# A change to a kernel

A Trainium2 kernel in Tile for eight cores. Each change is traced through the code before it is run; then its result is given, and at the end why.

## The inputs

From the reference program:

~~~python
kernel_name = 'mk_adaln_d1_jaxref_r4_0c9ad8'
~~~

The reference program's inputs, by name, type and shape, before any split over the cores:

~~~text
L0_attn_X_embed: bfloat16 [2, 4096, 256]
L0_attn_Wq: bfloat16 [256, 256]
L0_attn_bq: bfloat16 [256]
L0_attn_Wk: bfloat16 [256, 256]
L0_attn_bk: bfloat16 [256]
L0_attn_Wv: bfloat16 [256, 256]
L0_attn_bv: bfloat16 [256]
L0_attn_Wo: bfloat16 [256, 256]
L0_attn_bo: bfloat16 [256]
L0_ffn_Wg: bfloat16 [256, 8]
L0_ffn_bg: bfloat16 [8]
L0_ffn_W1: bfloat16 [8, 256, 512]
L0_ffn_b1: bfloat16 [8, 512]
L0_ffn_W2: bfloat16 [8, 512, 256]
L0_ffn_b2: bfloat16 [8, 256]
L0_ffn_gamma: bfloat16 [256]
L0_ffn_beta: bfloat16 [256]
L0_c: bfloat16 [2, 256]
L0_wmod: bfloat16 [256, 1536]
~~~

## The kernel

This version passes the check below.

~~~python
import math
import concourse.bass as bass
import concourse.tile as tile
from concourse import mybir
from concourse.masks import make_identity
F32 = mybir.dt.float32
BF16 = mybir.dt.bfloat16
I16 = mybir.dt.int16
ALU = mybir.AluOpType
ACTF = mybir.ActivationFunctionType
AX = mybir.AxisListType
PSUM = bass.MemoryType.PSUM
P = 128
D = 256
NB = 4
BT = 256
NG = 16
NE = 8
FF = 512
SCALE = 1.0 / 256.0
SHIFT = 40.0
LOG2E = 1.4426950408889634
QMUL = SCALE * 128.0 * LOG2E
ESC = math.log(2.0) / 128.0
SLOTS = (3, 2)
EXP_A = 0.33188182
EXP_B = 0.66855135 / 0.33188182
YBIAS = 128.0 * (127.0 + math.log2(EXP_A))
LN_EPS = 1e-5
ORDERED = {mybir.EngineType.PE, mybir.EngineType.DVE, mybir.EngineType.Activation, mybir.EngineType.Pool}
GROUPS = [list(range(8))]
def input_shard_spec():
    return {
        "L0_attn_X_embed": ("core_a", ("core_b", "hbm"), None),
        "L0_c": ("core_a", None),
    }
def kernel(tc: tile.TileContext, ins: dict, outs: list) -> None:
    nc = tc.nc
    with (
        tc.tile_pool(name="const", bufs=1) as cp,
        tc.tile_pool(name="blk", bufs=2) as bp,
        tc.tile_pool(name="ework", bufs=4) as ep,
        tc.tile_pool(name="work", bufs=1) as wp,
        tc.tile_pool(name="small", bufs=4) as sp,
        tc.tile_pool(name="dram", bufs=2, space=bass.MemoryType.DRAM) as dp,
        tc.tile_pool(name="psS", bufs=1, space=PSUM) as psS,
        tc.tile_pool(name="psR", bufs=1, space=PSUM) as psR,
        tc.tile_pool(name="psM", bufs=2, space=PSUM) as psM,
        nc.allow_low_precision("bf16 operands"),
        nc.allow_non_contiguous_dma("small parameter loads"),
    ):
        _body(tc, nc, ins, outs, cp, bp, ep, wp, sp, dp, psS, psR, psM)
def _body(tc, nc, ins, outs, cp, bp, ep, wp, sp, dp, psS, psR, psM):
    X = ins["L0_attn_X_embed"]
    state = {"alone": True, "n": 0}
    def view(t, shape):
        v = t[0 : shape[0], 0 : math.prod(shape[1:])]
        return v if len(shape) == 2 else v.rearrange("p (a b) -> p a b", a=shape[1])
    def score_tile():
        n = SLOTS[state["n"] % 2]
        state["n"] += 1
        return psS.tile([P, n * 512], F32, name=f"sc{n}", tag=f"sc{n}"), n
    def unit():
        return psM.tile([P, 512], F32, name="unit", tag="unit")
    def mps(shape, dt=F32):
        t = unit()[:]
        return view(t if dt == F32 else t.bitcast(dt), shape)
    x_sb = cp.tile([P, 8, D], BF16, name="x_sb")
    xv = X.rearrange("a (t p) d -> p (a t) d", p=P)
    c_col = cp.tile([P, 2], BF16, name="c_col")
    nc.scalar.dma_start(out=c_col[:], in_=ins["L0_c"].rearrange("o (k p) -> p (o k)", p=P))
    nc.sync.dma_start(out=x_sb[:, 0:2], in_=xv[:, 0:2])
    wmod = cp.tile([P, 2, 6 * D], BF16, name="wmod")
    wmv = ins["L0_wmod"].rearrange("(k p) m -> p k m", p=P)
    nc.scalar.dma_start(out=wmod[:, :, 0 : 2 * D], in_=wmv[:, :, 0 : 2 * D])
    def load_w(name, m, eng):
        t = cp.tile([P, 2, m], BF16, name=name)
        eng.dma_start(out=t[:], in_=ins[name].rearrange("(k p) m -> p k m", p=P))
        return t
    def load_col(name, eng):
        t = cp.tile([P, 2], BF16, name=name + "_col")
        eng.dma_start(out=t[:], in_=ins[name].rearrange("(k p) -> p k", p=P))
        f = cp.tile([P, 2], F32, name=name + "_f")
        nc.scalar.copy(f[:], t[:])
        return f
    wk = load_w("L0_attn_Wk", D, nc.sync)
    wq = load_w("L0_attn_Wq", D, nc.sync)
    bk_f = load_col("L0_attn_bk", nc.sync)
    bq_f = load_col("L0_attn_bq", nc.scalar)
    bv_f = load_col("L0_attn_bv", nc.sync)
    wv = load_w("L0_attn_Wv", D, nc.scalar)
    nc.scalar.dma_start(out=wmod[:, :, 2 * D :], in_=wmv[:, :, 2 * D :])
    mhalf = cp.tile([P, 2], F32, name="mhalf")
    nc.gpsimd.memset(mhalf[:], -0.5)
    ident = cp.tile([P, P], BF16, name="ident")
    make_identity(nc, ident[:])
    ones_rf = cp.tile([1, P], F32, name="ones_rf")
    nc.vector.memset(ones_rf[:], 1.0)
    qTs = [cp.tile([P, 8, BT], BF16, name=f"qT{i}") for i in range(2)]
    kTs = [cp.tile([P, NG, BT], BF16, name=f"kT{i}") for i in range(2)]
    nc.vector.memset(kTs[0][:], 0.0)
    nc.vector.memset(qTs[0][:], 0.0)
    wz = [cp.tile([P, 48], BF16, name=f"wz{i}") for i in range(4)]
    identf = cp.tile([P, P], F32, name="identf")
    gsum = cp.tile([P, 8], BF16, name="gsum")
    def more_constants():
        nc.gpsimd.tensor_copy(identf[:], ident[:])
        nc.vector.tensor_reduce(gsum[:], ident[:].rearrange("p (g x) -> p g x", x=16), AX.X, ALU.add)
        for t in wz:
            nc.gpsimd.memset(t[:], 0.0)
    s_col = cp.tile([P, 2], BF16, name="s_col")
    th = sp.tile([P, 2], F32, name="th")
    nc.scalar.activation(th[:], c_col[:], ACTF.Tanh, scale=0.5)
    nc.vector.tensor_scalar(th[:], th[:], 1.0, 0.5, ALU.add, ALU.mult)
    nc.vector.tensor_tensor(s_col[:], th[:], c_col[:], ALU.mult)
    def mod_cols(p0, name):
        t = cp.tile([P, 2, 2], F32, name=name)
        mp = mps([P, 2, 2])
        for n in range(2):
            for m in range(2):
                for k in range(2):
                    o = (p0 + n) * D + m * P
                    nc.tensor.matmul(
                        mp[:, n, m : m + 1], lhsT=wmod[:, k, o : o + P], rhs=s_col[:, k : k + 1],
                        start=k == 0, stop=k == 1,
                    )
        nc.vector.tensor_copy(t[:, 0], mp[:, 0])
        nc.vector.tensor_scalar(t[:, 1], mp[:, 1], 1.0, None, ALU.add)
        return t[:, 0], t[:, 1]
    sa, ca = mod_cols(0, "mod_a")
    late = {}
    def prep():
        kT0 = kTs[0]
        w1 = cp.tile([P, NE, 2, FF], BF16, name="w1")
        w2 = cp.tile([P, NE, 4, D], BF16, name="w2")
        w1v = ins["L0_ffn_W1"].rearrange("e (k p) f -> p e k f", p=P)
        w2v = ins["L0_ffn_W2"].rearrange("e (k p) d -> p e k d", p=P)
        wo = load_w("L0_attn_Wo", D, nc.sync)
        def bcast_row(name, n):
            t = cp.tile([P, n], BF16, name=name + "_bc")
            nc.gpsimd.dma_start(out=t[:], in_=ins[name][:].partition_broadcast(P))
            return t
        bo_bc = bcast_row("L0_attn_bo", D)
        bg_bc = bcast_row("L0_ffn_bg", NE)
        gam_bc = bcast_row("L0_ffn_gamma", D)
        bet_bc = bcast_row("L0_ffn_beta", D)
        yield 0
        late["wg"] = load_w("L0_ffn_Wg", NE, nc.sync)
        b2 = cp.tile([NE, D], BF16, name="b2")
        nc.sync.dma_start(out=b2[:], in_=ins["L0_ffn_b2"][:])
        b1_ld = cp.tile([NE, FF], BF16, name="b1_ld")
        nc.sync.dma_start(out=b1_ld[:], in_=ins["L0_ffn_b1"][:])
        nc.sync.dma_start(out=x_sb[:, 2:8], in_=xv[:, 2:8])
        for e in range(0, NE, 2):
            nc.gpsimd.tensor_copy(w1[:, e, 0, 0:1], kT0[:, NG - 1, 0:1])
            nc.gpsimd.tensor_copy(w2[:, e, 0, 0:1], kT0[:, NG - 1, 0:1])
            nc.sync.dma_start(out=w1[:, e : e + 2], in_=w1v[:, e : e + 2])
            nc.sync.dma_start(out=w2[:, e : e + 2], in_=w2v[:, e : e + 2])
        nc.gpsimd.memset(kTs[1][:], 0.0)
        nc.gpsimd.memset(qTs[1][:], 0.0)
        yield 0
        late["sb"], late["cb"] = mod_cols(3, "mod_b")
        yield 0
        gab = cp.tile([P, 2, D], F32, name="gab")
        gp = mps([P, 2, D])
        for n, part in enumerate((2, 5)):
            for k in range(2):
                nc.tensor.matmul(
                    gp[:, n], lhsT=s_col[:, k : k + 1].to_broadcast([P, P]),
                    rhs=wmod[:, k, part * D : (part + 1) * D], start=k == 0, stop=k == 1,
                )
        nc.vector.tensor_copy(gab[:], gp)
        yield 0
        gmag = wp.tile([P, 2, D], F32, name="gmag", bufs=1)
        gsgn = wp.tile([P, 2, D], F32, name="gsgn", bufs=1)
        nc.vector.tensor_scalar(gsgn[:], gab[:], 0.0, 2.0, ALU.is_ge, ALU.mult)
        nc.vector.tensor_scalar(gsgn[:], gsgn[:], -1.0, None, ALU.add)
        nc.vector.scalar_tensor_tensor(gmag[:], gab[:], -1.0, gab[:], ALU.mult, ALU.max)
        nc.vector.scalar_tensor_tensor(gab[:], gmag[:], 0.25, gsgn[:], ALU.max, ALU.mult)
        wo_g = cp.tile([P, 2, D], BF16, name="wo_g")
        for k in range(2):
            nc.gpsimd.tensor_tensor(wo_g[:, k], wo[:, k], gab[:, 0], ALU.mult)
        gbo = cp.tile([P, D], F32, name="gbo")
        nc.gpsimd.tensor_tensor(gbo[:], bo_bc[:], gab[:, 0], ALU.mult)
        ggam = cp.tile([P, D], F32, name="ggam")
        nc.gpsimd.tensor_tensor(ggam[:], gam_bc[:], gab[:, 1], ALU.mult)
        gbet = cp.tile([P, D], F32, name="gbet")
        nc.gpsimd.tensor_tensor(gbet[:], bet_bc[:], gab[:, 1], ALU.mult)
        bg_f = cp.tile([P, NE], F32, name="bg_f")
        nc.gpsimd.tensor_copy(bg_f[:], bg_bc[:])
        b1c = cp.tile([P, 4, NE], F32, name="b1c")
        late.update(w1=w1, w2=w2, b2=b2, wo_g=wo_g, gbo=gbo, ggam=ggam, gbet=gbet, bg_f=bg_f, b1c=b1c)
        yield 0
        tp = mps([P, 4, NE], BF16)
        for ft in range(4):
            nc.tensor.transpose(tp[:, ft], b1_ld[:, ft * P : (ft + 1) * P], ident[0:NE, 0:NE])
        nc.vector.tensor_copy(b1c[:], tp)
        yield 0
    def ln_stats(srcs, n2):
        mv = sp.tile([P, 2, 2], F32, name="mv" + n2)
        for t in range(2):
            st = sp.tile([P, 6], F32, name="st" + n2)
            nc.vector.bn_stats(st[:], srcs[t])
            nc.vector.bn_aggr(mv[:, t], st[:])
        rs = sp.tile([P, 2], F32, name="rs" + n2)
        ve = sp.tile([P, 2], F32, name="ve" + n2)
        nc.vector.tensor_scalar(ve[:], mv[:, :, 1], LN_EPS, None, ALU.add)
        nc.gpsimd.tensor_tensor(rs[:], ve[:], mhalf[:], ALU.pow)
        return mv, rs
    def to_feature_major(dst, src, sc, sh):
        tp = mps([P, 4, P], BF16)
        for k in range(2):
            for t in range(2):
                nc.tensor.transpose(tp[:, 2 * k + t], src[:, t, k * P : (k + 1) * P], ident[:])
        yield 1
        for k in range(2):
            src_k = tp[:, 2 * k : 2 * k + 2].rearrange("p a b -> p (a b)")
            if state["alone"] and k:
                nc.scalar.activation(dst[:, k], src_k, ACTF.Identity, bias=sh[:, k : k + 1], scale=sc[:, k : k + 1])
            else:
                nc.vector.tensor_scalar(dst[:, k], src_k, sc[:, k : k + 1], sh[:, k : k + 1], ALU.mult, ALU.add)
        yield 2
    blocks = [dict() for _ in range(NB)]
    def proj(j):
        b = blocks[j]
        xs = [x_sb[:, 2 * j + t] for t in range(2)]
        mv, rs = ln_stats(xs, "1")
        if j == 0:
            more_constants()
        yield 2
        yield 2
        xh = wp.tile([P, 2, D], BF16, name="xh")
        for t in range(2):
            nc.vector.tensor_scalar(xh[:, t], xs[t], mv[:, t, 0:1], rs[:, t : t + 1], ALU.subtract, ALU.mult)
        yield 2
        hT = bp.tile([P, 2, BT], BF16, name="hT")
        yield from to_feature_major(hT, xh, ca, sa)
        def project(wt, evac):
            pp = mps([P, 2, BT])
            for m in range(2):
                for k in range(2):
                    nc.tensor.matmul(pp[:, m], lhsT=wt[:, k, m * P : (m + 1) * P], rhs=hT[:, k], start=k == 0, stop=k == 1)
            yield 1
            for m in range(2):
                evac(m, pp[:, m])
            yield 0
        kT, qT = kTs[j % 2], qTs[j % 2]
        kd = dp.tile([P, 2, BT], BF16, name="kd")
        qd = dp.tile([P, 2, BT], BF16, name="qd")
        kn = wp.tile([P, 2, BT], BF16, name="kn", bufs=1)
        qn = wp.tile([P, 2, BT], BF16, name="qn", bufs=1)
        ksq = wp.tile([P, 2, BT], BF16, name="ksq", bufs=1)
        qsq = wp.tile([P, 2, BT], BF16, name="qsq", bufs=1)
        def evac_k(m, ps):
            if state["alone"] and m:
                nc.scalar.activation(kn[:, m], ps, ACTF.Identity, bias=bk_f[:, m : m + 1], scale=1.0)
            else:
                nc.vector.tensor_scalar(kn[:, m], ps, bk_f[:, m : m + 1], None, ALU.add)
            nc.sync.dma_start(out=kd[:, m], in_=kn[:, m])
        def evac_q(m, ps):
            nc.vector.tensor_scalar(qn[:, m], ps, bq_f[:, m : m + 1], QMUL, ALU.add, ALU.mult)
            (nc.scalar if state["alone"] else nc.sync).dma_start(out=qd[:, m], in_=qn[:, m])
        yield from project(wk, evac_k)
        yield from project(wq, evac_q)
        kdv = kd[:].rearrange("(g x) m l -> x m g l", x=16)
        qdv = qd[:].rearrange("(g x) m l -> x m g l", x=16)
        for i in range(2):
            for m in range(2):
                nc.sync.dma_start(out=kT[64 * i : 64 * i + 16, m * 8 : m * 8 + 8], in_=kdv[:, m])
            (nc.scalar if state["alone"] else nc.sync).dma_start(out=qT[64 * i : 64 * i + 16], in_=qdv[:, i])
        def norms():
            nc.vector.tensor_tensor(qsq[:], qn[:], qn[:], ALU.mult)
            nc.vector.tensor_tensor(ksq[:], kn[:], kn[:], ALU.mult)
            yield 2
            npm = mps([P, 64])
            for w, sq in enumerate((qsq, ksq)):
                for t in range(2):
                    for m in range(2):
                        o = w * 32 + t * 16 + m * 8
                        nc.tensor.matmul(npm[:, o : o + 8], lhsT=sq[:, m, t * P : (t + 1) * P], rhs=gsum[:], start=True, stop=True)
            yield 1
            qmx = sp.tile([P, 1], F32, name="qmx")
            nc.vector.tensor_reduce(qmx[:], npm[:, 0:32], AX.X, ALU.max)
            nb = bp.tile([P, 2 * NG], F32, name="nb")
            nc.vector.tensor_scalar(nb[:], npm[:, 32:64], -0.5 * ESC * QMUL, SHIFT, ALU.mult, ALU.add)
            yield 2
            qt = mps([1, P])
            nc.tensor.transpose(qt, qmx[:], identf[:])
            yield 1
            q1 = sp.tile([1, 1], F32, name="q1")
            nc.vector.tensor_reduce(q1[:], qt, AX.X, ALU.max)
            yield 2
            qb = mps([P, 1])
            nc.tensor.matmul(qb, lhsT=ones_rf[:], rhs=q1[:], start=True, stop=True)
            yield 1
            qbs = sp.tile([P, 1], F32, name="qbs")
            nc.vector.tensor_scalar(qbs[:], qb, -0.5 * ESC / QMUL, None, ALU.mult)
            nc.vector.tensor_scalar(nb[:], nb[:], qbs[:], None, ALU.add)
            nbd = bp.tile([P, 2 * NG], F32, name="nbd")
            nc.vector.tensor_scalar(nbd[:], nb[:], 1.0 / ESC, YBIAS, ALU.mult, ALU.add)
            b["nb"], b["nbd"], b["kT"], b["qT"] = nb, nbd, kT, qT
            yield 0
        def evac_v(m, ps):
            nc.vector.tensor_scalar(vT[:, m], ps, bv_f[:, m : m + 1], None, ALU.add)
        vT = bp.tile([P, 2, BT], BF16, name="vT")
        b["vT"] = vT
        if state["alone"]:
            yield from norms()
            yield from project(wv, evac_v)
        else:
            yield from project(wv, evac_v)
            yield from norms()
    def attn(j, side):
        b = blocks[j]
        qT, kT, nb = b["qT"], b["kT"], b["nb"]
        R = psR.tile([P, 2, BT], F32, name="R")
        b["R"] = R
        zall = bp.tile([P, 32], F32, name="zall")
        b["zall"] = zall
        nbd = b["nbd"]
        st = {"live": [iter(g) for g in side], "held": None}
        def advance(g):
            r = next(g, None)
            if r is None:
                st["live"].remove(g)
            st["held"] = g if r == 1 else None
            return r
        def step():
            late_one = None
            if st["held"] is not None:
                g = st["held"]
                if advance(g) == 2:
                    late_one = g
            for g in st["live"]:
                if g is not late_one:
                    if advance(g) is not None:
                        return
        def flush():
            if st["held"] is not None:
                advance(st["held"])
        def rsum(bt, E, n):
            w = wz[bt % 4]
            par, cbk = divmod(n, 2)
            for q in range(4):
                g = cbk * 8 + q * 2 + par
                i, s, o = g // 8, (g % 8) // 2, g % 2
                col = (s * 2 + i) * 512 + o * 256
                lo = 16 - 16 * par
                nc.tensor.matmul(
                    R[32 * q : 32 * q + 32, cbk], lhsT=w[:, lo : lo + 32], rhs=E[:, col : col + 256],
                    start=(bt == 0 and par == 0), stop=(bt == 31 and par == 1),
                    tile_position=(0, 32 * q), skip_group_check=True,
                )
        def score(dst, bt, p):
            half, g = divmod(bt, NG)
            s, i = divmod(p, 2)
            nc.tensor.matmul(
                dst, lhsT=kT[64 * i : 64 * i + 64, g, half * P : (half + 1) * P],
                rhs=qT[64 * i : 64 * i + 64, 2 * s : 2 * s + 2].rearrange("p a b -> p (a b)"),
                start=True, stop=True, tile_position=(64 * i, 0),
            )
        pend = []
        ready = []
        def take_z(ent):
            bt, E, zp, nz = ent[:4]
            if len(ent) > 4:
                p0, pw, w2 = ent[4:]
                nc.vector.scalar_tensor_tensor(
                    E[:, p0 * 512 :], w2, EXP_B, pw.bitcast(BF16), ALU.add, ALU.mult, accum_out=zp[:, nz : nz + 1],
                )
                nz += 1
            yield
            nc.vector.tensor_reduce(zall[:, bt : bt + 1], zp[:, 0:nz], AX.X, ALU.add)
            yield
            nc.vector.reciprocal(wz[bt % 4][:, 16:32], zall[:, bt : bt + 1].to_broadcast([P, 16]))
            ready.append((bt, E))
        def pick(bt, age):
            if pend and (pend[0][0] <= bt - age or len(pend[0]) == 4 and pend[0][0] < bt):
                return take_z(pend.pop(0))
            return iter(())
        def quarters(n):
            for _ in range(n):
                if not due:
                    return
                rsum(*due[0], rq[0])
                rq[0] += 1
                if rq[0] == 4:
                    rq[0] = 0
                    due.pop(0)
        pend = []
        ready, aged, due, rq = [], [], [], [0]
        def work(bt, E, zp, nz, p0):
            n = 8 - p0
            yi = None
            if n:
                flush()
                yi = ep.tile([P, 1536], I16, name="yi", bufs=1)
            def power(k):
                du = unit()
                score(du[:], bt, p0 + k)
                nc.vector.tensor_scalar(yi[:, k * 512 : (k + 1) * 512], du[:], nbd[:, bt : bt + 1], 0.0, ALU.add, ALU.max)
            ent = (bt, E, zp, nz)
            for c in range(nz):
                here = range(n)[2 * c : 2 * c + 2]
                for k in here:
                    power(k)
                quarters(2)
                z = pick(bt, 2)
                next(z, None)
                next(z, None)
                if here and here[-1] == n - 1:
                    um = ep.tile([P, 1536], I16, name="um", bufs=2)
                    pw = ep.tile([P, 1536], I16, name="pw", bufs=3)
                    w2 = ep.tile([P, 1536], F32, name="w2", bufs=2)
                    w = n * 512
                    nc.vector.tensor_scalar(um[:, :w], yi[:, :w], 127, 0x3F80, ALU.bitwise_and, ALU.bitwise_or)
                    uf = um[:, :w].bitcast(BF16)
                    nc.gpsimd.tensor_tensor(w2[:, :w], uf, uf, ALU.mult)
                    next(z, None)
                    nc.vector.tensor_scalar(pw[:, :w], yi[:, :w], 0x7F80, None, ALU.bitwise_and)
                    ent += (p0, pw[:, :w], w2[:, :w])
                if n < 3 and not here:
                    step()
                    bal[1] += 850
                for _ in z:
                    pass
                if c == nz - 1:
                    pend.append(ent)
                yield
        bal = [0.0, 0.0]
        job = iter(())
        for bt in range(32):
            E = ep.tile([P, 4096], BF16, name="E", bufs=6)
            zp = sp.tile([P, 4], F32, name="zp", bufs=8)
            nz = 2 if bal[1] <= bal[0] else 3
            total = sum(SLOTS[(state["n"] + c) % 2] for c in range(nz))
            p0 = 0
            for c in range(nz):
                sc, n = score_tile()
                for u in range(n):
                    score(sc[:, u * 512 : (u + 1) * 512], bt, p0 + u)
                nc.scalar.activation(
                    E[:, p0 * 512 : (p0 + n) * 512], sc[:], ACTF.Exp,
                    bias=nb[:, bt : bt + 1], scale=ESC, accum_out=zp[:, c : c + 1],
                )
                p0 += n
                bal[0] += 427 * n + 236
                next(job, None)
                if c == 0:
                    due += aged
                    aged[:] = ready
                    ready.clear()
                    job = work(bt, E, zp, nz, total)
            bal[1] += 240 + 1560 * (8 - total)
        for _ in job:
            pass
        while pend:
            for _ in pick(99, 1):
                pass
        due += aged + ready
        quarters(99)
        n_left = 0
        while st["live"]:
            step()
            n_left += 1
        print("left", j, n_left, bal)
    def post(j, alone):
        b = blocks[j]
        w1, w2, b1c = late["w1"], late["w2"], late["b1c"]
        oT = wp.tile([P, 2, BT], BF16, name="oT")
        nc.vector.tensor_tensor(oT[:], b["R"][:], b["vT"][:], ALU.mult)
        xb = wp.tile([P, 2, D], F32, name="xb", bufs=1)
        for t in range(2):
            nc.gpsimd.tensor_tensor(xb[:, t], x_sb[:, 2 * j + t], late["gbo"][:], ALU.add)
        yield 2
        x1 = wp.tile([P, 2, D], F32, name="x1", bufs=1)
        ap = mps([P, 2, D])
        for t in range(2):
            for k in range(2):
                nc.tensor.matmul(ap[:, t], lhsT=oT[:, k, t * P : (t + 1) * P], rhs=late["wo_g"][:, k], start=k == 0, stop=k == 1)
        yield 1
        nc.vector.tensor_tensor(x1[:], ap, xb[:], ALU.add)
        yield 0
        mv, rs = ln_stats([x1[:, 0], x1[:, 1]], "2")
        yield 2
        yield 2
        xh = wp.tile([P, 2, D], BF16, name="xh2")
        for t in range(2):
            nc.vector.tensor_scalar(xh[:, t], x1[:, t], mv[:, t, 0:1], rs[:, t : t + 1], ALU.subtract, ALU.mult)
        yield 2
        h2 = wp.tile([P, 2, BT], BF16, name="h2")
        yield from to_feature_major(h2, xh, late["cb"], late["sb"])
        xg = wp.tile([P, 2, D], F32, name="xg", bufs=1)
        for t in range(2):
            nc.gpsimd.tensor_tensor(xg[:, t], x1[:, t], late["gbet"][:], ALU.add)
        yield 0
        gates = wp.tile([P, 2, NE], F32, name="gates")
        gatb = wp.tile([P, 2, NE], BF16, name="gatb")
        lp = mps([P, 2, NE])
        for t in range(2):
            for k in range(2):
                nc.tensor.matmul(lp[:, t], lhsT=h2[:, k, t * P : (t + 1) * P], rhs=late["wg"][:, k], start=k == 0, stop=k == 1)
        yield 1
        lg = sp.tile([P, 2, NE], F32, name="lg")
        nc.vector.tensor_tensor(lg[:], lp, late["bg_f"][:].rearrange("p (a e) -> p a e", a=1).to_broadcast([P, 2, NE]), ALU.add)
        m8 = sp.tile([P, 2, 8], F32, name="m8")
        lm = sp.tile([P, 2, NE + 1], F32, name="lm")
        for t in range(2):
            nc.vector.max(m8[:, t], lg[:, t])
        for t in range(2):
            nc.vector.tensor_scalar(lm[:, t, 0:NE], lg[:, t], m8[:, t, 0:1], None, ALU.subtract)
        nc.vector.tensor_tensor(lm[:, :, NE], m8[:, :, 1], m8[:, :, 0], ALU.subtract)
        nc.vector.memset(m8[:, :, 2:8], 3e38)
        yield 2
        ex = sp.tile([P, 2, NE + 1], F32, name="ex")
        nc.scalar.activation(ex[:], lm[:], ACTF.Exp)
        rep = sp.tile([P, 2, NE], F32, name="rep")
        for t in range(2):
            nc.vector.match_replace(rep[:, t], m8[:, t], lg[:, t], 3e38)
        nc.vector.tensor_tensor(rep[:], rep[:], lg[:], ALU.not_equal)
        yield 2
        rd = sp.tile([P, 2], F32, name="rd")
        nc.vector.tensor_scalar(rd[:], ex[:, :, NE], 1.0, None, ALU.add)
        nc.vector.reciprocal(rd[:], rd[:])
        for t in range(2):
            nc.vector.scalar_tensor_tensor(gates[:, t], ex[:, t, 0:NE], rd[:, t : t + 1], rep[:, t], ALU.mult, ALU.mult)
        nc.vector.tensor_copy(gatb[:], gates[:])
        yield 2
        y = wp.tile([P, 2, D], F32, name="y", bufs=1)
        def y_start():
            gT = wp.tile([NE, 2, P], BF16, name="gT")
            tp = mps([NE, 2, P], BF16)
            for t in range(2):
                nc.tensor.transpose(tp[:, t], gatb[:, t], ident[:])
            yield 1
            nc.vector.tensor_copy(gT[:], tp)
            yield 2
            yp = mps([P, 2, D])
            for t in range(2):
                nc.tensor.matmul(yp[:, t], lhsT=gT[:, t], rhs=late["b2"][:], start=True, stop=False, skip_group_check=True)
                for k in range(2):
                    nc.tensor.matmul(
                        yp[:, t, k * P : (k + 1) * P], lhsT=h2[:, k, t * P : (t + 1) * P], rhs=ident[:],
                        start=False, stop=True, skip_group_check=True,
                    )
            yield 1
            nc.vector.tensor_copy(y[:], yp)
            yield 0
        if not alone:
            yield from y_start()
        def up(h1, hp, e, f0):
            for a in range(2):
                for k in range(2):
                    o = (f0 + a) * P
                    nc.tensor.matmul(hp[:, a], lhsT=w1[:, e, k, o : o + P], rhs=h2[:, k], start=k == 0, stop=k == 1)
            yield 1
            for a in range(2):
                ft = f0 + a
                if alone and a:
                    nc.scalar.activation(h1[:, ft], hp[:, a], ACTF.Relu, bias=b1c[:, ft, e : e + 1], scale=1.0)
                else:
                    nc.vector.tensor_scalar(h1[:, ft], hp[:, a], b1c[:, ft, e : e + 1], 0.0, ALU.add, ALU.max)
        def down(yp, h1, e):
            for t in range(2):
                for ft in range(4):
                    nc.tensor.matmul(yp[:, t], lhsT=h1[:, ft, t * P : (t + 1) * P], rhs=w2[:, e, ft], start=ft == 0, stop=ft == 3)
            yield 1
            for t in range(2):
                nc.vector.scalar_tensor_tensor(y[:, t], yp[:, t], gates[:, t, e : e + 1], y[:, t], ALU.mult, ALU.add)
        def part(sc, n):
            return sc[:, n * 512 : (n + 1) * 512].rearrange("p (a b) -> p a b", a=2)
        pend = None
        for e in range(NE):
            h1 = wp.tile([P, 4, BT], BF16, name="h1", bufs=3)
            if alone:
                sc, _ = score_tile()
                for n in range(2):
                    yield from up(h1, part(sc, n), e, 2 * n)
                if e == 0:
                    yield from y_start()
                if pend is not None:
                    yield from down(*pend)
                pend = (unit()[:].rearrange("p (a b) -> p a b", a=2), h1, e)
            else:
                for n in range(2):
                    yield from up(h1, mps([P, 2, BT]), e, 2 * n)
                    yield 0
                if pend is not None:
                    yield from down(mps([P, 2, D]), *pend)
                    yield 0
                pend = (h1, e)
        if alone:
            yield from down(*pend)
        else:
            yield from down(mps([P, 2, D]), *pend)
            yield 0
        mv, rs = ln_stats([y[:, 0], y[:, 1]], "3")
        yield 2
        yield 2
        o = wp.tile([P, 2, D], BF16, name="o")
        for t in range(2):
            nc.vector.tensor_scalar(y[:, t], y[:, t], mv[:, t, 0:1], rs[:, t : t + 1], ALU.subtract, ALU.mult)
            e = nc.vector if alone else nc.gpsimd
            e.tensor_tensor(y[:, t], y[:, t], late["ggam"][:], ALU.mult)
            e.tensor_tensor(o[:, t], y[:, t], xg[:, t], ALU.add)
        yield 0
        every = bp.tile([P, 8, 2 * D], BF16, name="every", bufs=1)
        with tc.collective(replica_groups=GROUPS, shared_outs=[every[:]], sems=1) as cc:
            (recv,) = cc.sems
            inc = cc.remote_dma_broadcast_einops(
                every[:], o[:].rearrange("p t d -> p (t d)"), remote_sem=recv, repeat="R p f -> S p R f"
            )
            cc.wait_inc(recv, inc, acquire=[every[:]])
        out = outs[0].rearrange("n l d -> (n l) d").rearrange("(r j t p) d -> j p r t d", r=8, j=NB, t=2)
        for t in range(2):
            nc.sync.dma_start(out=out[j][:, :, t], in_=every[:].rearrange("p r (t d) -> p r t d", t=2)[:, :, t])
        yield 0
    def chain(*gens):
        for g in gens:
            yield from g
    for _ in proj(0):
        pass
    state["alone"] = False
    for j in range(NB):
        gens = [proj(j + 1)] if j + 1 < NB else []
        if j == 0:
            gens = [chain(prep(), *gens)]
        else:
            gens.append(post(j - 1, False))
        with tc.manual_schedule(engines=ORDERED):
            attn(j, gens)
    state["alone"] = True
    for _ in post(NB - 1, True):
        pass
~~~

## The check

Each version is built for the chip and then run in the instruction-level simulator with its race detector on. The run must end, and the outputs must be finite and agree with the reference within bounds. A version can fail by a data race, a semaphore race, a deadlock, NaN or inf, wrong values, a read of memory that it has not written, or a refusal by the build. The simulator fills memory that was never written with NaN and refuses most reads of bytes that still belong to an earlier tile. Tile gives a tile its slot at its first write; tiles of one tag take their slots in the order in which the code first writes them, while other ready work may be reordered; a deadlock over slots is found when the kernel is built. The race detector takes semaphore waits and drains, with what follows from them, as order. Queue order serves between TensorE's matmuls and transposes, except in the row-tile case below; on another engine it does not order a compute instruction's write after an earlier compute instruction's read, whatever the distance. It also counts as data races, when nothing orders them, two engines on one PSUM bank and 32-partition quadrant, reads included; two matmuls from different row tiles of one tiling mode into one bank and quadrant; and two Pool instructions in which different Q7 cores both read or both write the same 16 partitions, the cores being counted from each operand's start partition. A wait on an engine's compute instruction covers its earlier compute instructions. Most reads of SBUF or PSUM bytes last written under another tensor's name are refused, padding included.

## Change 1, to the kernel above

~~~diff
--- before.py
+++ after.py
@@ -338,8 +338,7 @@
         def flush():
             if st["held"] is not None:
                 advance(st["held"])
-        def rsum(bt, E, n):
-            w = wz[bt % 4]
+        def rsum(w, E, n, first, last):
             par, cbk = divmod(n, 2)
             for q in range(4):
                 g = cbk * 8 + q * 2 + par
@@ -348,7 +347,7 @@
                 lo = 16 - 16 * par
                 nc.tensor.matmul(
                     R[32 * q : 32 * q + 32, cbk], lhsT=w[:, lo : lo + 32], rhs=E[:, col : col + 256],
-                    start=(bt == 0 and par == 0), stop=(bt == 31 and par == 1),
+                    start=first and par == 0, stop=last and par == 1,
                     tile_position=(0, 32 * q), skip_group_check=True,
                 )
         def score(dst, bt, p):
@@ -361,79 +360,84 @@
             )
         pend = []
         ready = []
-        def take_z(ent):
-            bt, E, zp, nz = ent[:4]
-            if len(ent) > 4:
-                p0, pw, w2 = ent[4:]
+        now = [0]
+        powers = []
+        pend = []
+        due, nr = [], [0]
+        nzs = [0]
+        sides = [0]
+        def power():
+            rec, k = powers.pop(0)
+            bt, p0, yi = rec["bt"], rec["p0"], rec["yi"]
+            du = unit()
+            score(du[:], bt, p0 + k)
+            nc.vector.tensor_scalar(yi[:, k * 512 : (k + 1) * 512], du[:], nbd[:, bt : bt + 1], 0.0, ALU.add, ALU.max)
+            return rec if p0 + k == 7 else None
+        def parts(rec):
+            w = (8 - rec["p0"]) * 512
+            um = ep.tile([P, 1536], I16, name="um", bufs=2)
+            pw = ep.tile([P, 1536], I16, name="pw", bufs=3)
+            w2 = ep.tile([P, 1536], F32, name="w2", bufs=2)
+            yi = rec["yi"]
+            nc.vector.tensor_scalar(um[:, :w], yi[:, :w], 127, 0x3F80, ALU.bitwise_and, ALU.bitwise_or)
+            uf = um[:, :w].bitcast(BF16)
+            nc.gpsimd.tensor_tensor(w2[:, :w], uf, uf, ALU.mult)
+            nc.vector.tensor_scalar(pw[:, :w], yi[:, :w], 0x7F80, None, ALU.bitwise_and)
+            rec.update(pw=pw[:, :w], w2=w2[:, :w])
+            pend.append((now[0] + 3, rec))
+        def take_z(rec):
+            E, zp, nz = rec["E"], rec["zp"], rec["nz"]
+            if "pw" in rec:
                 nc.vector.scalar_tensor_tensor(
-                    E[:, p0 * 512 :], w2, EXP_B, pw.bitcast(BF16), ALU.add, ALU.mult, accum_out=zp[:, nz : nz + 1],
+                    E[:, rec["p0"] * 512 :], rec["w2"], EXP_B, rec["pw"].bitcast(BF16), ALU.add, ALU.mult,
+                    accum_out=zp[:, nz : nz + 1],
                 )
                 nz += 1
             yield
-            nc.vector.tensor_reduce(zall[:, bt : bt + 1], zp[:, 0:nz], AX.X, ALU.add)
+            zc = zall[:, rec["bt"] : rec["bt"] + 1]
+            nc.vector.tensor_reduce(zc, zp[:, 0:nz], AX.X, ALU.add)
             yield
-            nc.vector.reciprocal(wz[bt % 4][:, 16:32], zall[:, bt : bt + 1].to_broadcast([P, 16]))
-            ready.append((bt, E))
-        def pick(bt, age):
-            if pend and (pend[0][0] <= bt - age or len(pend[0]) == 4 and pend[0][0] < bt):
-                return take_z(pend.pop(0))
-            return iter(())
-        def quarters(n):
+            w = wz[nzs[0] % 4]
+            nc.vector.reciprocal(w[:, 16:32], zc.to_broadcast([P, 16]))
+            due.append((now[0] + 2, w, E))
+            nzs[0] += 1
+        def quarters(n, t):
             for _ in range(n):
-                if not due:
+                if not due or due[0][0] > t:
                     return
-                rsum(*due[0], rq[0])
-                rq[0] += 1
-                if rq[0] == 4:
-                    rq[0] = 0
+                k = nr[0]
+                rsum(*due[0][1:], k % 4, k < 4, k >= 124)
+                nr[0] += 1
+                if k % 4 == 3:
                     due.pop(0)
-        pend = []
-        ready, aged, due, rq = [], [], [], [0]
-        def work(bt, E, zp, nz, p0):
-            n = 8 - p0
-            yi = None
-            if n:
+        def slot():
+            now[0] += 1
+            t = now[0]
+            rec = None
+            z = iter(())
+            behind = sides[0] * 72 < t * SIDE
+            if powers:
                 flush()
-                yi = ep.tile([P, 1536], I16, name="yi", bufs=1)
-            def power(k):
-                du = unit()
-                score(du[:], bt, p0 + k)
-                nc.vector.tensor_scalar(yi[:, k * 512 : (k + 1) * 512], du[:], nbd[:, bt : bt + 1], 0.0, ALU.add, ALU.max)
-            ent = (bt, E, zp, nz)
-            for c in range(nz):
-                here = range(n)[2 * c : 2 * c + 2]
-                for k in here:
-                    power(k)
-                quarters(2)
-                z = pick(bt, 2)
-                next(z, None)
-                next(z, None)
-                if here and here[-1] == n - 1:
-                    um = ep.tile([P, 1536], I16, name="um", bufs=2)
-                    pw = ep.tile([P, 1536], I16, name="pw", bufs=3)
-                    w2 = ep.tile([P, 1536], F32, name="w2", bufs=2)
-                    w = n * 512
-                    nc.vector.tensor_scalar(um[:, :w], yi[:, :w], 127, 0x3F80, ALU.bitwise_and, ALU.bitwise_or)
-                    uf = um[:, :w].bitcast(BF16)
-                    nc.gpsimd.tensor_tensor(w2[:, :w], uf, uf, ALU.mult)
-                    next(z, None)
-                    nc.vector.tensor_scalar(pw[:, :w], yi[:, :w], 0x7F80, None, ALU.bitwise_and)
-                    ent += (p0, pw[:, :w], w2[:, :w])
-                if n < 3 and not here:
-                    step()
-                    bal[1] += 850
-                for _ in z:
-                    pass
-                if c == nz - 1:
-                    pend.append(ent)
-                yield
+                rec = power()
+            if not powers or behind:
+                sides[0] += 1
+                step()
+            quarters(2, t)
+            if pend and pend[0][0] <= t:
+                z = take_z(pend.pop(0)[1])
+            next(z, None)
+            if rec is not None:
+                parts(rec)
+            for _ in z:
+                pass
+        SIDE = 44
         bal = [0.0, 0.0]
-        job = iter(())
         for bt in range(32):
             E = ep.tile([P, 4096], BF16, name="E", bufs=6)
             zp = sp.tile([P, 4], F32, name="zp", bufs=8)
             nz = 2 if bal[1] <= bal[0] else 3
             total = sum(SLOTS[(state["n"] + c) % 2] for c in range(nz))
+            rec = dict(bt=bt, E=E, zp=zp, nz=nz, p0=total)
             p0 = 0
             for c in range(nz):
                 sc, n = score_tile()
@@ -445,25 +449,23 @@
                 )
                 p0 += n
                 bal[0] += 427 * n + 236
-                next(job, None)
-                if c == 0:
-                    due += aged
-                    aged[:] = ready
-                    ready.clear()
-                    job = work(bt, E, zp, nz, total)
-            bal[1] += 240 + 1560 * (8 - total)
-        for _ in job:
-            pass
-        while pend:
-            for _ in pick(99, 1):
-                pass
-        due += aged + ready
-        quarters(99)
+                slot()
+            if total < 8:
+                rec["yi"] = ep.tile([P, 1536], I16, name="yi", bufs=2)
+                powers += [(rec, k) for k in range(8 - total)]
+            else:
+                pend.append((now[0] + 2, rec))
+            bal[1] += 240 + 1560 * (8 - total) + 850 * SIDE / 32
+        while pend or powers:
+            if pend:
+                pend[0] = (0, pend[0][1])
+            slot()
+        quarters(999, 9999)
         n_left = 0
         while st["live"]:
             step()
             n_left += 1
-        print("left", j, n_left, bal)
+        print("left", j, n_left, sides, bal)
     def post(j, alone):
         b = blocks[j]
         w1, w2, b1c = late["w1"], late["w2"], late["b1c"]
~~~

### Trace

1. The diff, in order.
   - `rsum` takes `w`, `first`, `last` in place of `bt`. It touches R (one PSUM bank, tag "R", `bufs=1`) and the `wz` columns.
   - `work`, `pick` and the `ready`/`aged` lists go. `power`, `parts`, `take_z`, `quarters` and `slot` replace them, with tiles um, pw, w2 (2, 3, 2 slots), psM "unit" (2 slots) and `wz[nzs[0] % 4]`.
   - Side work is paced by `behind = sides[0] * 72 < t * SIDE`; `flush()` runs in each slot that has powers.
   - The main loop calls `slot()` once per score tile. yi goes from 1 to 2 slots, and `bal[1]` gains 850*44/32 = 1168.75 per bt.
   - The tail loop and the print change.

2. Loop by hand for `attn(0)`, with `state["n"]` = 0. A two-tile bt adds 2607 to bal[0] and 6088.75 to bal[1]. A total of 8 adds 4124 and 1408.75; a total of 7 adds 3697 and 2968.75.
   - bt0: nz 2, total 5. bt1: tiles 3,2,3, total 8. bt2: tiles 2,3,2, total 7, leaving bal (10428, 10466.25). bt3: total 8, leaving (14552, 11875). bt4: nz 2, total 5.
   - From bt4 the totals repeat as 5, 7, 8, the difference drifting by only 38.25 per period.
   - Slots: 2+3+3+3 = 11, then nine periods of 8, then 2 for bt31, which makes 85. `state["n"]` is therefore odd when `attn(1)` begins.

3. Do the `wz` columns get rewritten before their matmuls are issued? In `attn(0)` record 0 is taken at t=8 and summed at t=10 and 11; record 1 is taken at t=9 and summed at 12 and 13; record 4 is taken at 19 and summed at 21 and 22. At the end record 31 is taken at slot 89, when record 27 is long summed. Never more than four records are outstanding, so column reuse closes. E with 6 slots also closes: E(10) needs record 4, whose last matmul is issued at t=22, in bt8.

4. Are the accumulation flags altered? `k < 4` with par 0 gives start on the first record's n=0 and n=1, and `k >= 124` gives stop on the last record. Records are taken first in, first out, so record 0 comes first, and the sequence of start flags is the same four-call sequence as `bt == 0`. No new arithmetic arises here.

5. Do yi, um, pw and w2 rotate safely? A record's three powers are issued before its `parts`. A next record's yi is written only after the earlier record's powers leave the list, and the next but one reuses a slot whose readers are already issued. The operands keep the engines and dtypes of the replaced lines. Closed.

6. Side work now decides when `post(j-1)` starts. For j=1, `gens` is `[proj(2), post(0)]`. `step()` returns at the first generator whose `advance` is not None, so post moves only if proj is the `late_one`: the held generator returned 2 from inside `step()`. `flush()` also advances the held generator, but it discards the returned value. Can `flush()` consume the one return that lets post in?

7. `proj` yields 2 (after the statistics), 2, 2 (after xh), 1 (after the transposes), 2 (after their evacuation). The projections for k, q and v follow, each giving 1 then 0; norms come after that. The only 1-to-2 pair ahead of `evac_v` is the transpose pair.

8. `attn(1)` from n=85: bt0 uses tiles 2,3, total 5; bt1 has bal 6088.75 > 2607, so it takes 2,3,2, total 7, and leaves one power in the list. bt2 starts at n=90 and totals 8.
   - t=1, t=2: no powers, so proj takes its first and second yields; sides 2.
   - t=3: first power; 144 < 132 is false and two powers remain, so no step.
   - t=4: 144 < 176, a step; xh is issued.
   - t=5: the last power empties the list, so a step follows; the transposes are issued, proj yields 1 and is held.
   - After bt1 one power is queued.
   - t=6: `if powers:` runs `flush()`, which advances proj through the evacuation to its 2, and that value is dropped. The power empties the list, and the step advances proj again into the k projection, yielding 1.
   - t=7: evac_k returns 0, so no late one; the loop advances proj to the q matmuls.
   - t=8: evac_q, then the v matmuls.
   - t=9: bt2 totals 8, so there are no powers; the step runs `evac_v`, then enters norms.
   Up to here post(0) has not been entered at all.

9. What does `evac_v` need at t=9? `vT = bp.tile(...)` is in the pool with `bufs=2`. vT(0) and vT(1) hold the two slots, so the first write of vT(2) needs vT(0) to be released. The reader of vT(0) is `nc.vector.tensor_tensor(oT[:], b["R"][:], b["vT"][:], ALU.mult)`, the first instruction of post(0), still unissued. `evac_v` and that oT line are both Vector instructions, and `manual_schedule(engines=ORDERED)` includes DVE. The write stands ahead of the oT line on the engine and waits for a slot that only the oT line can free.

10. Could post get in just afterwards and save the order? At t=10 `step()` runs before `quarters`: proj goes to the norm matmuls and yields 1. Then `quarters(2, 10)` issues the first `rsum` of `attn(1)`. R has one slot, and R(0) is read by the same oT line, so this PE write also stands ahead of its releaser. Post first enters at t=11, when the held norms return 2. Reordering is excluded on these engines, so nothing moves the oT line forward.

11. Does `attn(0)` meet the same fault? Its only generator is the prep-then-proj(1) chain, and vT(1) takes the second free slot, so the cycle appears first in `attn(1)`. The unit tag is no earlier trouble: `flush()` evacuates the held unit before each power, so at most one unit stays unevacuated.

12. Weighing: wz, E, yi and the flags hold. The finding depends on the odd count of 85 tiles and on fixed Python control flow, so it does not vary with timing. vT(2) on the Vector queue, and R(1) on the TensorE queue after it, wait for an instruction placed behind them. Slot cycles are found while the kernel is built, before any value or race can be judged. The forecast is a deadlock over slots.

Verdict before the run: it deadlocks (chance of passing: 4 in 100).

### Result

The version deadlocked.

~~~text
concourse.bass_interp.DeadlockException: Deadlock detected!
Tile vT_1890 (needed by I-1905, InstTensorScalarPtr from kernel.py::304) is waiting for a slot of tag 'vT' (without tag= or offset=, a tile's tag is its name) of pool 'blk' (bufs=2); all of that tag's slots are held by vT_241, vT_614.
If the tiles on a line above must be live at the same time, raise bufs= for their tag or give some of them another tag.
Core 0, ins I-1906, InstTensorScalarPtr from kernel.py::304 deadlocked waiting for instruction I-1905, InstTensorScalarPtr from kernel.py::304 to start in instruction I-1906
Core 0, ins I-1907, InstTensorTensor from kernel.py::272 deadlocked waiting for instruction I-1906, InstTensorScalarPtr from kernel.py::304 to start in instruction I-1907
Core 0, ins I-1908, InstTensorTensor from kernel.py::273 deadlocked waiting for instruction I-1907, InstTensorTensor from kernel.py::272 to start in instruction I-1908
Core 0, ins I-1909, InstTensorScalarPtr from kernel.py::391 deadlocked waiting for instruction I-1908, InstTensorTensor from kernel.py::273 to start in instruction I-1909
Core 0, ins I-1910, InstTensorReduce from kernel.py::398 deadlocked waiting for instruction I-1909, InstTensorScalarPtr from kernel.py::391 to complete in instruction I-1910
Core 0, ins I-1911, InstReciprocal from kernel.py::401 deadlocked waiting for instruction I-1910, InstTensorReduce from kernel.py::398 to complete in instruction I-1911
Core 0, ins I-1918, InstMatmult from kernel.py::280 deadlocked waiting for instruction I-1907, InstTensorTensor from kernel.py::272 to complete in instruction I-1918
Core 0, ins I-1919, InstMatmult from kernel.py::280 deadlocked waiting for instruction I-1907, InstTensorTensor from kernel.py::272 to complete in instruction I-1919
Core 0, ins I-1919, InstMatmult from kernel.py::280 deadlocked waiting for instruction I-1918, InstMatmult from kernel.py::280 to start in instruction I-1919
Core 0, ins I-1920, InstMatmult from kernels/tile_own_cb
~~~

## Trying a fix

Step 9 found it: vT_1890 is vT(2), I-1905 its evac_v write, and vT_241 and vT_614 are vT(0) and vT(1). Step 10 adds R, whose bank has no spare. The repair must issue post(j-1)'s oT before both, so it advances post once before the score loop.

~~~diff
--- before.py
+++ after.py
@@ -432,4 +432,6 @@
                 pass
         SIDE = 44
+        if j:
+            advance(st["live"][-1])
         bal = [0.0, 0.0]
         for bt in range(32):
~~~

The last generator is post(j-1) for j = 1, 2, 3. Its first part issues the oT multiply, releasing vT(j-1) and R(j-1) before their successors are written, whatever the pacing; R(j-1)'s matmuls are already issued. It yields 2, so nothing is held. E, yi, wz and unit keep their margins under the 5, 8, 7 totals as well. The second yi slot leaves SBUF tight, about 211,000 of about 212,800 bytes. Chance of passing: 87 in 100.

The patched version passed the check.

The run confirms that issuing the first part of post(j-1) ahead of the slots clears the cycle over vT; it was simulated only, not run on a chip. That oT had to come before the R write as well is more than the code asks: oT is a Vector instruction, and nothing that it needs stands behind that write on TensorE, so the wait for R closes no cycle of its own. This cures the fault and keeps the new pacing. It gives up the start of proj's Vector work ahead of oT. `flush()` still drops a returned 2, another place to mend. The 211,000 bytes are an estimate that the pass does not test.

## Why change 1 failed

Under `manual_schedule(engines=ORDERED)` each listed engine keeps the order in the code. When a rotating tile's next write needs a slot, the last reader of the tile that holds it must therefore not stand behind that write on the same engine, nor wait for anything that does. The rule comes from the code, and the message bears it out. The passing kernel appended post in the same place and had the same slots for vT and R. There `flush()` ran once at the start of a block with powers, and the steps were paced differently, so post entered in time.

On a chip. The build stops while the instructions are being ordered, so no program exists and nothing reaches a chip.

The trace in hindsight. The forecast was right, and steps 8 and 9 decided it. The message fits slot 9: I-1907 and I-1908 are qsq and ksq, I-1909 to I-1911 the z chain of record 1, and I-1918 a norm matmul of slot 10. The balances, the 85 tiles and the slot numbers recount as written. Step 1 overstates that the `ready` list goes: the line `ready = []` stays, though nothing reads it any more. Step 6 is false in "post moves only if proj is the `late_one`"; once proj has run out, `step()` advances post as well. That lies after the window, so the finding stands. The R(1) write of step 10 does wait for oT, but only vT(2) holds oT back, so this wait is a consequence and not a second cycle; it is not in the printed part of the message.

To carry over. When a change alters how interleaved generators are paced under a fixed engine order, follow every yielded value, those that a helper discards included, and check, for each write that needs a slot, that the last reader which frees it neither stands behind that write on the same engine nor depends on anything that does.
